# A change to a kernel

A Trainium2 kernel in raw Bass. Each change is traced through the code before it is run; then its result is given, and at the end why.

## The kernel

This version passes the check below. Parts that the changes do not touch are left out, as marked.

~~~python
from contextlib import ExitStack
import concourse.bass as bass
from concourse import mybir
F32 = mybir.dt.float32
F32R = mybir.dt.float32r
ACT = mybir.ActivationFunctionType
ALU = mybir.AluOpType
AX_X = mybir.AxisListType.X
P = 128
PASSES = ((0, 0), (0, 1), (1, 0))
V_S0, V_A0, V_B0, V_E1, V_E2, V_D3, V_C, V_SB1, V_SB2, NVEC = range(10)
def modulated_conv_kernel(nc, x, cond, weights, biases, mod_w, mod_b, out):
    B, C, L = x.shape
    LAYERS, _, _, K = weights.shape
    STYLE = cond.shape[1]
    PAIRS = B // 2
    HALF = L // 2
    SCALE2 = 1.0 / (C * K * K)
    SCALE = float(SCALE2 ** 0.5)
    EPS = 1e-8
    BP = B + 2
    XW = L + 12
    NXS = HALF + 6
    NJ = (HALF + 4) // 2
    NM = HALF - 2
    NR, NA, NH = 5, 4, 7
    EDGE = 3
    ctx = ExitStack()
    with ctx:
        def sb(name, shape, dt=F32):
            return ctx.enter_context(nc.sbuf_tensor(name, shape, dt))
        def ps(name, shape):
            return ctx.enter_context(nc.psum_tensor(name, shape, F32))
        def sem(name):
            return ctx.enter_context(nc.semaphore(name))
# ... lines 36 to 46 stand in the diff
        style2 = sb("style2", [P, LAYERS, B])
        wsq = sb("wsq", [C, LAYERS, C, K])
        wsum = sb("wsum", [C, LAYERS, C])
        wsumT = sb("wsumT", [C, LAYERS, 2, C])
        dt_ = sb("dt_", [P, LAYERS, B])
        dq = sb("dq", [P, LAYERS, B])
        dr = sb("dr", [P, LAYERS, B])
# ... lines 54 to 62 stand in the diff
        w0_hl = sb("w0_hl", [P, 2, 2, P], F32R)
        y_st = sb("y_st", [C, 6, C])
        z_st = sb("z_st", [P, 3, P])
        o_st = sb("o_st", [P, 3, C])
        xe = sb("xe", [C, 2, B, 8])
        xse = sb("xse", [C, 2, B, 8])
        x0e = sb("x0e", [C, 2, B, 7])
        ye = sb("ye", [P, 2, B, 6])
        ze = sb("ze", [P, 2, B, 5])
# ... lines 72 to 83 stand in the diff
        ot = per_slot(sb, "ot", [C, L])
        p_l0 = per_slot(ps, "p_l0", [P, 2, 512])
        p_out = per_slot(ps, "p_out", [P, 512])
        p_R = ps("p_R", [P, 512])
        p_H = ps("p_H", [P, 512])
# ... lines 89 to 102 stand in the diff
        xr_made = per_slot(sem, "xr_made")
        l0_done = per_slot(sem, "l0_done")
# ... lines 105 to 111 stand in the diff
        Hh_made = sem("Hh_made")
        Hl_made = sem("Hl_made")
        H_placed = per_slot(sem, "H_placed")
        main_done = per_slot(sem, "main_done")
        out_made = per_slot(sem, "out_made")
        edge_put = per_slot(sem, "edge_put")
        stored = per_slot(sem, "stored")
        def wait(eng, s, value):
            if not isinstance(value, int) or value > 0:
                eng.wait_ge(s, value)
        def col(v, n, lo=0, hi=P):
            return vec[lo:hi, v, bass.ds(n, 1)]
# ... lines 124 to 140 stand in the diff
                    pool.memset(H_st[s][rows, :, block, :].bitcast(F32), 0.0).then_inc(zeroed, 1)
                    count += 1
            pool.wait_ge(zeroed, count)
            pool.wait_ge(made["oe"], 1)
            def put_edges(p):
                for s in range(2):
                    wait(pool, stored[s], 16 * p)
                    n = p * 2 + s
                    pool.tensor_copy(ot[s][:, 0:EDGE], oe[:, bass.ds(n, 1), 0, :].rearrange("c a n -> c (a n)"))\
                        .then_inc(edge_put[s], 1)
                    pool.tensor_copy(ot[s][:, L - EDGE:L], oe[:, bass.ds(n, 1), 1, :].rearrange("c a n -> c (a n)"))\
                        .then_inc(edge_put[s], 1)
            put_edges(0)
            with pool.Fori(1, PAIRS) as p:
# ... lines 155 to 174 stand in the diff
                sp.dma_start(H_st[1][0:C, :, 0:NH, :].bitcast(F32), H_hl[C:P].bitcast(F32)).then_inc(H_placed[1], 16)
                sp.dma_start(H_st[1][C:P, :, 1:NH + 1, :].bitcast(F32), H_hl[C:P].bitcast(F32)).then_inc(H_placed[1], 16)
            def store(s, p):
                n = p * 2 + s
                wait(sp, out_made[s], 2 * (p + 1))
# ... lines 180 to 202 stand in the diff
            store(1, p)
            for s in range(2):
                store(s, PAIRS - 1)
            for s in range(2):
                sp.wait_ge(stored[s], 16 * PAIRS)
# ... lines 208 to 266 stand in the diff
                wait(pe, R_evac[0], p + 1)
                wait(pe, R_evac[1], p + 1)
                for c in range(3):
                    for s in range(2):
                        ins = pe.matmul(p_H[s * C:(s + 1) * C, c * C:(c + NR) * C], F_st[:, c, :],
                                        R_sb[s][:].rearrange("p a c -> p (a c)"), start=(c == 0), stop=(c == 2),
                                        skip_group_check=True)
                ins.then_inc(H_done, 1)
            def layer0(s, p):
                wait(pe, xl_made[s], p + 1)
                wait(pe, x0_evac[s], p)
                for bank in range(2):
                    for q, (a, b) in enumerate(PASSES):
                        for st in range(2):
                            e0 = bank * NJ + st
                            ins = pe.matmul(p_l0[s][:, bank, 0:NJ], w0_hl[:, a, st, :], xs[s][:, b, e0:e0 + NJ],
                                            start=(q == 0 and st == 0), stop=(q == 2 and st == 1))
                ins.then_inc(l0_done[s], 1)
            def main(s, p):
                if s == 0:
                    wait(pe, H_placed[0], 2 * (p + 1))
                else:
                    wait(pe, H_placed[1], 32 * (p + 1))
                wait(pe, x0l_made[s], p + 1)
                wait(pe, out_made[s], 2 * p)
                for q, (a, b) in enumerate(PASSES):
                    for t in range(4):
                        blk = NH - 1 - 2 * t
                        ins = pe.matmul(p_out[s][:, 0:NM],
# ... lines 296 to 333 stand in the diff
                compose_R(1, p + 1)
                layer0(0, p + 1)
# ... lines 336 to 356 stand in the diff
                act.activation(R_sb[s][:].rearrange("p a c -> p (a c)"), p_R[:, 0:NR * C], ACT.Copy,
                               scale=col(V_E1, p * 2 + s)).then_inc(R_evac[s], 1)
            def evac_x0(s, p):
                wait(act, l0_done[s], p + 1)
                wait(act, x0l_made[s], p)
                n = p * 2 + s
                act.activation(x0f[s][:], p_l0[s][:, :, 0:NJ], ACT.Identity, scale=col(V_A0, n),
                               bias=col(V_B0, n)).then_inc(x0_evac[s], 1)
            def evac_H(p):
                wait(act, H_done, p + 1)
                wait(act, H_placed[0], 2 * p)
# ... lines 368 to 411 stand in the diff
                if s2 is None:
                    step(dve.tensor_scalar(o, a, s1, None, op0), name)
                else:
# ... lines 415 to 498 stand in the diff
                wait(dve, x0_evac[s], p + 1)
                wait(dve, main_done[s], p)
                src = x0f[s][:].rearrange("p a j -> p (a j)")
# ... lines 502 to 508 stand in the diff
                                  H_hl[:, 0].bitcast(F32), ALU.subtract).then_inc(Hl_made, 1)
                dve.wait_ge(Hl_made, p + 1)
                wait(dve, main_done[0], p)
                for h in range(2):
                    dve.tensor_copy(H_st[0][h * C:(h + 1) * C, :, h:h + NH, :], H_hl[0:C].bitcast(F32))\
                       .then_inc(H_placed[0], 1)
            def finish(s, p):
                wait(dve, main_done[s], p + 1)
                wait(dve, xr_made[s], p + 1)
                wait(dve, stored[s], 16 * p)
                n = p * 2 + s
                k = NM - 1
                for h, (m0, c0) in enumerate(((1, EDGE + 1), (0, EDGE))):
                    cols = slice(c0, c0 + 2 * k - 1, 2)
# ... lines 523 to 585 stand in the diff
def kernel(**inputs):
    import numpy as _np
    import concourse.bacc as _bacc
# ... lines 589 to 601 left out
~~~

## The check

Each version is built for the chip and then run in the instruction-level simulator with its race detector on. The run must end, and the outputs must be finite and agree with the reference within bounds. A version can fail by a data race, a semaphore race, a deadlock, NaN or inf, wrong values, a read of memory that it has not written, or a refusal by the build. The simulator fills memory that was never written with NaN and refuses most reads of bytes that still belong to an earlier tile.

## Change 1, to the kernel above

~~~diff
--- before.py
+++ after.py
@@ -36,11 +36,12 @@
         def per_slot(make, name, *a):
             return [make(f"{name}{s}", *a) for s in range(2)]
         ident = sb("ident", [P, P])
-        wn = sb("wn", [P, LAYERS, C, K])
+        wn = sb("wn", [C, LAYERS, C, K])
         mwn = sb("mwn", [P, 2, STYLE])
         cn = sb("cn", [B, STYLE])
-        bias = sb("bias", [P, LAYERS])
-        mbias = sb("mbias", [P, LAYERS])
+        bn = sb("bn", [LAYERS, 2, C])
+        biases2 = sb("biases2", [P, 2, LAYERS])
+        mbias, bias = biases2[:, 0], biases2[:, 1]
         mwT = sb("mwT", [P, LAYERS, 2, C])
         cT = sb("cT", [P, B])
         style = sb("style", [P, LAYERS, B])
@@ -54,9 +55,10 @@
         da = sb("da", [P, LAYERS, B])
         dm = sb("dm", [P, LAYERS, B])
         vec = sb("vec", [P, NVEC, BP])
-        blur = sb("blur", [P, 2, 8, C])
+        blur = sb("blur", [C, 2, 8, C])
         F_st = sb("F_st", [P, 3, C])
         V_st = sb("V_st", [P, 2, P])
+        V_hl = sb("V_hl", [P, 2, 2, P], F32R)
         G_mv = sb("G_mv", [P, NA, C])
         w0T = sb("w0T", [P, K, C])
         w0_st = sb("w0_st", [P, 2, P])
@@ -72,12 +74,12 @@
         yc = sb("yc", [P, B])
         zc = sb("zc", [P, B])
         oe = sb("oe", [C, B, 2, EDGE])
-        xin = per_slot(sb, "xin", [P, XW])
+        xin = [per_slot(sb, f"xin{par}_", [P, XW]) for par in range(2)]
         xs = per_slot(sb, "xs", [P, 2, NXS], F32R)
         xr = per_slot(sb, "xr", [C, L])
         x0f = per_slot(sb, "x0f", [P, 2, NJ])
         x0 = per_slot(sb, "x0", [P, 2, 2 * NJ], F32R)
-        A_sb = per_slot(sb, "A_sb", [P, NA, C])
+        A_sb = per_slot(sb, "A_sb", [P, 2, NA, C], F32R)
         R_sb = per_slot(sb, "R_sb", [P, NR, C])
         H_hl = sb("H_hl", [P, 2, NH, C], F32R)
         H_st = per_slot(sb, "H_st", [P, 2, NH + 1, C], F32R)
@@ -89,14 +91,18 @@
         zeroed = sem("zeroed")
         ident_made = sem("ident_made")
         w_loaded = sem("w_loaded")
-        s_loaded = sem("s_loaded")
+        mw_loaded = sem("mw_loaded")
+        cond_loaded = sem("cond_loaded")
+        b_loaded = sem("b_loaded")
         e_loaded = sem("e_loaded")
         x_loaded = per_slot(sem, "x_loaded")
-        put = {n: sem(f"put_{n}") for n in ("styleT", "w02T", "wsumT", "style", "demod", "GT", "FT",
-                                            "x0e", "ye", "ze", "oe")}
-        made = {n: sem(f"made_{n}") for n in ("wsum", "styleT", "style2", "blur", "dt", "vec", "weights",
-                                              "xse", "x0e", "ye", "ze", "c", "oe")}
+        put = {n: sem(f"put_{n}") for n in ("styleT", "w0T", "w2T", "wsumT", "style", "demod", "GT", "FT",
+                                            "x0e", "ye", "ze", "oe", "zc", "oc")}
+        copied = {n: sem(f"copied_{n}") for n in ("styleT", "w0_st", "w0h", "G_mv", "F_st", "rest")}
+        made = {n: sem(f"made_{n}") for n in ("wsum", "wsumT", "style2", "blur", "dt", "s0", "vec", "V", "w0l", "y_st",
+                                              "zc", "xse", "x0e", "ye", "ze", "yc", "c", "oe")}
         dve_step = sem("dve_step")
+        act_step = sem("act_step")
         sqrt_done = sem("sqrt_done")
         xh_made = per_slot(sem, "xh_made")
         xl_made = per_slot(sem, "xl_made")
@@ -105,7 +111,8 @@
         x0_evac = per_slot(sem, "x0_evac")
         x0h_made = per_slot(sem, "x0h_made")
         x0l_made = per_slot(sem, "x0l_made")
-        A_made = per_slot(sem, "A_made")
+        Ah_made = per_slot(sem, "Ah_made")
+        Al_made = per_slot(sem, "Al_made")
         R_done = per_slot(sem, "R_done")
         R_evac = per_slot(sem, "R_evac")
         H_done = sem("H_done")
@@ -124,17 +131,17 @@
         block = ctx.enter_context(nc.Block())
         @block.gpsimd
         def _(pool):
-            for s in range(2):
-                pool.memset(xin[s][:, 0:2], 0.0).then_inc(zeroed, 1)
-                pool.memset(xin[s][:, L:XW], 0.0).then_inc(zeroed, 1)
-            pool.memset(xe[:], 0.0).then_inc(zeroed, 1)
+            for par in range(2):
+                for s in range(2):
+                    pool.memset(xin[par][s][:, 0:2], 0.0).then_inc(zeroed, 1)
+                    pool.memset(xin[par][s][:, L:XW], 0.0).then_inc(zeroed, 1)
             pool.memset(ident[:], 0.0).then_inc(zeroed, 1)
-            pool.wait_ge(zeroed, 6)
+            pool.wait_ge(zeroed, 9)
             pool.affine_select(out=ident[:], in_=ident[:], compare_op=ALU.not_equal, fill=1.0, base=0,
                                pattern=[[-1, P]], channel_multiplier=1).then_inc(ident_made, 1)
-            for t in (blur, V_st, w0_st, z_st, x0e, ye, ze, vec):
+            for t in (w0_st, V_st, vec, blur, xe, z_st, x0e, ye, ze):
                 pool.memset(t[:], 0.0).then_inc(zeroed, 1)
-            count = 14
+            count = 18
             for s in range(2):
                 for rows, block in ((slice(0, C), NH), (slice(C, P), 0)):
                     pool.wait_ge(zeroed, count)
@@ -155,20 +162,16 @@
                 put_edges(p)
         @block.sync
         def _(sp):
-            sp.dma_start(mwn[:], mod_w.rearrange("(t l) c s -> (l c) t s", t=2)).then_inc(s_loaded, 16)
-            sp.dma_start(cn[:], cond).then_inc(s_loaded, 16)
-            for h in range(2):
-                rows = slice(h * C, h * C + C)
-                sp.dma_start(wn[rows], weights.rearrange("l o i k -> o l i k")).then_inc(w_loaded, 16)
-                sp.dma_start(mbias[rows], mod_b.rearrange("l c -> c l"), allow_slow_non_contiguous=True).then_inc(s_loaded, 16)
-                sp.dma_start(bias[rows], biases.rearrange("l c -> c l"), allow_slow_non_contiguous=True).then_inc(s_loaded, 16)
-            def load(s, p):
+            sp.dma_start(wn[:], weights.rearrange("l o i k -> o l i k")).then_inc(w_loaded, 16)
+            sp.dma_start(mwn[:], mod_w.rearrange("(t l) c s -> (l c) t s", t=2)).then_inc(mw_loaded, 16)
+            sp.dma_start(cn[:], cond).then_inc(cond_loaded, 16)
+            def load(s, p, par):
                 n = p * 2 + s
-                wait(sp, xl_made[s], p)
-                wait(sp, xr_made[s], p)
+                wait(sp, xl_made[s], p - 1)
+                wait(sp, xr_made[s], p - 1)
                 src = x[bass.ds(n, 1), :, :].rearrange("a c l -> (a c) l")
-                sp.dma_start(xin[s][0:C, 2:2 + L], src).then_inc(x_loaded[s], 16)
-                sp.dma_start(xin[s][C:P, 1:1 + L], src).then_inc(x_loaded[s], 16)
+                sp.dma_start(xin[par][s][0:C, 2:2 + L], src).then_inc(x_loaded[s], 16)
+                sp.dma_start(xin[par][s][C:P, 1:1 + L], src).then_inc(x_loaded[s], 16)
             def place_H(p):
                 wait(sp, Hl_made, p + 1)
                 wait(sp, main_done[1], p)
@@ -180,23 +183,28 @@
                 wait(sp, edge_put[s], 2 * (p + 1))
                 dst = out[bass.ds(n, 1), :, :].rearrange("a c l -> (a c) l")
                 sp.dma_start(dst, ot[s][:]).then_inc(stored[s], 16)
-            sp.wait_ge(zeroed, 5)
-            load(0, 0)
-            load(1, 0)
+            sp.wait_ge(zeroed, 8)
+            load(0, 0, 0)
+            sp.dma_start(bn[:, 0, :], mod_b).then_inc(b_loaded, 16)
+            sp.dma_start(bn[:, 1, :], biases).then_inc(b_loaded, 16)
+            load(1, 0, 0)
+            load(0, 1, 1)
+            load(1, 1, 1)
+            sp.wait_ge(zeroed, 14)
             sp.dma_start(xe[:, 0, :, 1:8], x[:, :, 0:7].rearrange("b c n -> c b n")).then_inc(e_loaded, 16)
             sp.dma_start(xe[:, 1, :, 0:7], x[:, :, L - 7:L].rearrange("b c n -> c b n")).then_inc(e_loaded, 16)
             place_H(0)
-            load(0, 1)
-            load(1, 1)
-            def turn(p):
+            def turn(p, par):
+                load(0, p + 2, par)
                 store(0, p)
-                load(0, p + 2)
+                load(1, p + 2, par)
                 place_H(p + 1)
                 store(1, p)
-                load(1, p + 2)
-            turn(0)
-            with sp.Fori(1, PAIRS - 2) as p:
-                turn(p)
+            turn(0, 0)
+            turn(1, 1)
+            with sp.Fori(1, PAIRS // 2 - 1) as i:
+                turn(i * 2, 0)
+                turn(i * 2 + 1, 1)
             p = PAIRS - 2
             store(0, p)
             place_H(p + 1)
@@ -208,59 +216,69 @@
         @block.tensor
         def _(pe):
             pe.wait_ge(ident_made, 1)
-            pe.wait_ge(s_loaded, 16 * 6)
+            pe.wait_ge(w_loaded, 16)
+            def transpose_taps(bank, l):
+                for k in range(K):
+                    for h in range(2):
+                        ins = pe.matmul(bank[h * C:(h + 1) * C, k * C:(k + 1) * C], wn[:, l, :, k],
+                                        ident[0:C, 0:C], start=True, stop=True)
+                return ins
+            transpose_taps(p_out[0], 0).then_inc(put["w0T"], 1)
+            pe.wait_ge(mw_loaded, 16)
+            pe.wait_ge(cond_loaded, 16)
             for t in range(2):
                 pe.transpose(p_l0[0][:, 0, t * P:(t + 1) * P], mwn[:, t, :], ident[:])
             pe.transpose(p_l0[0][:, 0, 2 * P:2 * P + B], cn[:], ident[0:B, 0:B]).then_inc(put["styleT"], 1)
-            pe.wait_ge(w_loaded, 32)
-            for m, l in enumerate((0, 2)):
-                for k in range(K):
-                    c0 = (m * K + k) * C
-                    for h in range(2):
-                        src = wn[0:C, l, :, k]
-                        ins = pe.matmul(p_out[0][h * C:(h + 1) * C, c0:c0 + C], src, ident[0:C, 0:C],
-                                        start=True, stop=True)
-            ins.then_inc(put["w02T"], 1)
             pe.wait_ge(made["wsum"], 1)
             for l in range(LAYERS):
                 ins = pe.transpose(p_l0[1][0:C, 0, l * C:(l + 1) * C], wsum[:, l, :], ident[0:C, 0:C])
             ins.then_inc(put["wsumT"], 1)
-            pe.wait_ge(made["styleT"], 1)
+            pe.wait_ge(b_loaded, 32)
+            for j in range(2):
+                b0 = LAYERS * B + j * LAYERS
+                for h in range(2):
+                    pe.matmul(p_l0[0][h * C:(h + 1) * C, 1, b0:b0 + LAYERS], bn[:, j, :], ident[0:LAYERS, 0:LAYERS],
+                              start=True, stop=True)
+            pe.wait_ge(copied["styleT"], 1)
             for l in range(LAYERS):
                 ins = pe.matmul(p_l0[0][:, 1, l * B:(l + 1) * B], mwT[:, l].rearrange("p a c -> p (a c)"), cT[:],
                                 start=True, stop=True)
             ins.then_inc(put["style"], 1)
+            pe.wait_ge(made["blur"], 1)
+            for m in range(NA):
+                k0 = (NA - 1 - m) * C
+                pe.transpose(p_out[1][:, k0:k0 + C], blur[:, 1, 2 * m:2 * m + 2, :].rearrange("p t i -> p (t i)"),
+                             ident[0:C, 0:C])
+            for m in range(3):
+                k0 = (NA + m) * C
+                ins = pe.transpose(p_out[1][:, k0:k0 + C],
+                                   blur[:, 1, 2 * m + 1:2 * m + 3, :].rearrange("p t i -> p (t i)"),
+                                   ident[0:C, 0:C])
+            ins.then_inc(put["GT"], 1)
+            pe.wait_ge(made["wsumT"], 1)
             pe.wait_ge(made["style2"], 1)
             for l in range(LAYERS):
                 ins = pe.matmul(p_l0[1][:, 1, l * B:(l + 1) * B], wsumT[:, l].rearrange("p a c -> p (a c)"),
                                 style2[0:C, l, :], start=True, stop=True)
             ins.then_inc(put["demod"], 1)
-            pe.wait_ge(made["blur"], 1)
-            for m in range(NA):
-                k0 = (NA - 1 - m) * C
-                pe.transpose(p_out[1][:, k0:k0 + C], blur[0:C, 1, 2 * m:2 * m + 2, :].rearrange("p t i -> p (t i)"),
-                             ident[0:C, 0:C])
-            for m in range(3):
-                k0 = (NA + m) * C
-                ins = pe.transpose(p_out[1][:, k0:k0 + C],
-                                   blur[0:C, 1, 2 * m + 1:2 * m + 3, :].rearrange("p t i -> p (t i)"),
-                                   ident[0:C, 0:C])
-            ins.then_inc(put["GT"], 1)
             for m in range(3):
                 ins = pe.transpose(p_R[:, m * C:(m + 1) * C],
-                                   blur[0:C, 0, 2 * m + 1:2 * m + 3, :].rearrange("p t i -> p (t i)"),
+                                   blur[:, 0, 2 * m + 1:2 * m + 3, :].rearrange("p t i -> p (t i)"),
                                    ident[0:C, 0:C])
             ins.then_inc(put["FT"], 1)
+            transpose_taps(p_H, 2).then_inc(put["w2T"], 1)
             def compose_R(s, p):
-                wait(pe, A_made[s], p + 1)
+                wait(pe, Al_made[s], p + 1)
                 if s == 0:
                     wait(pe, R_evac[1], p)
                 else:
                     wait(pe, R_evac[0], p + 1)
-                for b in range(2):
-                    ins = pe.matmul(p_R[:, b * C:(b + NA) * C], V_st[:, b, :],
-                                    A_sb[s][:].rearrange("p a c -> p (a c)"), start=(b == 0), stop=(b == 1),
-                                    skip_group_check=True)
+                for q, (a, b) in enumerate(PASSES):
+                    for st in range(2):
+                        ins = pe.matmul(p_R[:, st * C:(st + NA) * C], V_hl[:, a, st, :],
+                                        A_sb[s][:, b].rearrange("p a c -> p (a c)"),
+                                        start=(q == 0 and st == 0), stop=(q == 2 and st == 1),
+                                        skip_group_check=True)
                 ins.then_inc(R_done[s], 1)
             def compose_H(p):
                 wait(pe, Hl_made, p)
@@ -296,38 +314,53 @@
                                         H_st[s][:, a, blk:blk + 2, :].rearrange("p a c -> p (a c)"),
                                         x0[s][:, b, t:t + NM], start=(q == 0 and t == 0), stop=(q == 2 and t == 3))
                 ins.then_inc(main_done[s], 1)
-            pe.wait_ge(made["weights"], 1)
+            pe.wait_ge(made["w0l"], 1)
+            pe.wait_ge(made["style2"], 1)
+            pe.wait_ge(copied["styleT"], 1)
+            layer0(0, 0)
+            pe.wait_ge(made["V"], 1)
+            pe.wait_ge(copied["F_st"], 1)
             compose_R(0, 0)
+            pe.wait_ge(made["dt"], 1)
+            layer0(1, 0)
             compose_R(1, 0)
-            layer0(0, 0)
+            pe.wait_ge(copied["rest"], 1)
+            pe.wait_ge(made["yc"], 1)
+            for k in range(3):
+                ins = pe.matmul(p_out[1][:, 0:B], z_st[:, k, :], yc[:], start=(k == 0), stop=(k == 2))
+            ins.then_inc(put["zc"], 1)
             compose_H(0)
-            layer0(1, 0)
-            pe.wait_ge(made["xse"], 1)
-            for k in range(K):
-                ins = pe.matmul(p_out[0][0:C, 0:2 * B * 6], w0T[0:C, k, :], xse[:, :, :, k:k + 6],
-                                start=(k == 0), stop=(k == K - 1))
-            ins.then_inc(put["x0e"], 1)
-            pe.wait_ge(made["x0e"], 1)
-            for k in range(K):
-                c = 4 - 2 * k
-                ins = pe.matmul(p_out[1][:, 0:2 * B * 5], y_st[:, c:c + 2, :].rearrange("p a c -> p (a c)"),
-                                x0e[:, :, :, k:k + 5], start=(k == 0), stop=(k == K - 1))
-            ins.then_inc(put["ye"], 1)
-            pe.wait_ge(made["ye"], 1)
-            nz = 2 * B * 4
+            pe.wait_ge(made["zc"], 1)
             for k in range(3):
-                pe.matmul(p_out[0][:, 0:nz], z_st[:, k, :], ye[:, :, :, k:k + 4], start=(k == 0), stop=(k == 2))
-            for k in range(3):
-                ins = pe.matmul(p_out[0][:, nz:nz + B], z_st[:, k, :], yc[:], start=(k == 0), stop=(k == 2))
-            ins.then_inc(put["ze"], 1)
-            pe.wait_ge(made["ze"], 1)
-            no = 2 * B * EDGE
-            for k in range(3):
-                pe.matmul(p_out[1][0:C, 0:no], o_st[:, k, :], ze[:, :, :, k:k + EDGE], start=(k == 0), stop=(k == 2))
-            for k in range(3):
-                ins = pe.matmul(p_out[1][0:C, no:no + B], o_st[:, k, :], zc[:], start=(k == 0), stop=(k == 2))
-            ins.then_inc(put["oe"], 1)
-            pe.wait_ge(made["oe"], 1)
+                ins = pe.matmul(p_out[1][0:C, 0:B], o_st[:, k, :], zc[:], start=(k == 0), stop=(k == 2))
+            ins.then_inc(put["oc"], 1)
+            p_e = p_l0[1][:, 0]
+            def edge_x0():
+                pe.wait_ge(made["xse"], 1)
+                pe.wait_ge(x0_evac[1], 1)
+                for k in range(K):
+                    ins = pe.matmul(p_e[0:C, 0:2 * B * 6], w0T[0:C, k, :], xse[:, :, :, k:k + 6],
+                                    start=(k == 0), stop=(k == K - 1))
+                ins.then_inc(put["x0e"], 1)
+            def edge_y():
+                pe.wait_ge(made["x0e"], 1)
+                for k in range(K):
+                    c = 4 - 2 * k
+                    ins = pe.matmul(p_e[:, 0:2 * B * 5], y_st[:, c:c + 2, :].rearrange("p a c -> p (a c)"),
+                                    x0e[:, :, :, k:k + 5], start=(k == 0), stop=(k == K - 1))
+                ins.then_inc(put["ye"], 1)
+            def edge_z():
+                pe.wait_ge(made["ye"], 1)
+                for k in range(3):
+                    ins = pe.matmul(p_e[:, 0:2 * B * 4], z_st[:, k, :], ye[:, :, :, k:k + 4],
+                                    start=(k == 0), stop=(k == 2))
+                ins.then_inc(put["ze"], 1)
+            def edge_out():
+                pe.wait_ge(made["ze"], 1)
+                for k in range(3):
+                    ins = pe.matmul(p_e[0:C, 0:2 * B * EDGE], o_st[:, k, :], ze[:, :, :, k:k + EDGE],
+                                    start=(k == 0), stop=(k == 2))
+                ins.then_inc(put["oe"], 1)
             def turn(p):
                 compose_R(0, p + 1)
                 main(0, p)
@@ -336,21 +369,54 @@
                 compose_H(p + 1)
                 main(1, p)
                 layer0(1, p + 1)
-            turn(0)
+            compose_R(0, 1)
+            edge_x0()
+            main(0, 0)
+            edge_y()
+            compose_R(1, 1)
+            layer0(0, 1)
+            edge_z()
+            compose_H(1)
+            pe.wait_ge(made["c"], 1)
+            main(1, 0)
+            edge_out()
+            pe.wait_ge(made["oe"], 1)
+            layer0(1, 1)
             with pe.Fori(1, PAIRS - 1) as p:
                 turn(p)
             main(0, PAIRS - 1)
             main(1, PAIRS - 1)
         @block.scalar
         def _(act):
-            act.wait_ge(made["dt"], 1)
-            act.activation(dq[:], dt_[:], ACT.Sqrt).then_inc(sqrt_done, 1)
-            act.wait_ge(made["vec"], 1)
-            def split_x(s, p):
+            def copy(o, a, signal=act_step):
+                act.activation(o, a, ACT.Copy).then_inc(signal, 1)
+            act.wait_ge(zeroed, 10)
+            act.wait_ge(put["w0T"], 1)
+            wT = p_out[0][:, 0:3 * C].rearrange("p (k c) -> p k c", c=C)
+            copy(w0_st[0:C, 0, 0:C], wT[0:C, 0])
+            copy(w0_st[C:P, 0, 0:C], wT[C:P, 1])
+            copy(w0_st[C:P, 0, C:P], wT[C:P, 0])
+            copy(w0_st[0:C, 1, 0:C], wT[0:C, 2])
+            copy(w0_st[0:C, 1, C:P], wT[0:C, 1])
+            copy(w0_st[C:P, 1, C:P], wT[C:P, 2], copied["w0_st"])
+            act.wait_ge(put["styleT"], 1)
+            copy(cT[:], p_l0[0][:, 0, 2 * P:2 * P + B])
+            for h in range(2):
+                copy(mwT[:, :, h, :], p_l0[0][:, 0, 0:2 * P].rearrange("p (l c) -> p l c", c=C),
+                     copied["styleT"] if h else act_step)
+            act.wait_ge(copied["w0_st"], 1)
+            copy(w0_hl[:, 0], w0_st[:], copied["w0h"])
+            act.wait_ge(put["GT"], 1)
+            act.activation(G_mv[:], p_out[1][:, 0:NA * C].rearrange("p (a c) -> p a c", c=C), ACT.Copy,
+                           scale=0.125).then_inc(copied["G_mv"], 1)
+            def split_x(s, p, par):
                 wait(act, x_loaded[s], 32 * (p + 1))
                 wait(act, l0_done[s], p)
-                act.activation(xs[s][:, 0, 0:NXS - 1], xin[s][:, 0:2 * NXS - 2:2], ACT.Copy,
+                act.activation(xs[s][:, 0, 0:NXS - 1], xin[par][s][:, 0:2 * NXS - 2:2], ACT.Copy,
                                scale=col(V_S0, p * 2 + s)).then_inc(xh_made[s], 1)
+            def make_A(s, p):
+                wait(act, R_done[s], p)
+                act.activation(A_sb[s][:, 0], G_mv[:], ACT.Copy, scale=col(V_E2, p * 2 + s)).then_inc(Ah_made[s], 1)
             def evac_R(s, p):
                 wait(act, R_done[s], p + 1)
                 wait(act, H_done, p)
@@ -368,44 +434,74 @@
                 wait(act, H_placed[1], 32 * p)
                 act.activation(H_hl[:, 0], p_H[:, 0:NH * C].rearrange("p (a c) -> p a c", c=C), ACT.Copy)\
                    .then_inc(Hh_made, 1)
-            def residual(s, p):
+            def residual(s, p, par):
                 wait(act, out_made[s], 2 * p)
-                act.activation(xr[s][:], xin[s][0:C, 2:2 + L], ACT.Identity, bias=col(V_C, p * 2 + s, 0, C))\
+                act.activation(xr[s][:], xin[par][s][0:C, 2:2 + L], ACT.Identity, bias=col(V_C, p * 2 + s, 0, C))\
                    .then_inc(xr_made[s], 1)
-            split_x(0, 0)
-            split_x(1, 0)
+            act.wait_ge(made["s0"], 1)
+            split_x(0, 0, 0)
+            act.wait_ge(made["dt"], 1)
+            act.activation(dq[:], dt_[:], ACT.Sqrt).then_inc(sqrt_done, 1)
+            split_x(1, 0, 0)
+            act.wait_ge(put["FT"], 1)
+            act.activation(F_st[:], p_R[:, 0:3 * C].rearrange("p (a c) -> p a c", c=C), ACT.Copy,
+                           scale=0.25).then_inc(copied["F_st"], 1)
+            act.wait_ge(made["vec"], 1)
+            act.wait_ge(copied["G_mv"], 1)
+            make_A(0, 0)
+            make_A(1, 0)
+            evac_x0(0, 0)
             evac_R(0, 0)
+            make_A(0, 1)
             evac_R(1, 0)
-            evac_x0(0, 0)
+            make_A(1, 1)
+            act.wait_ge(zeroed, 15)
+            act.wait_ge(put["w2T"], 1)
+            act.activation(o_st[:], p_out[1][:, NA * C:(NA + 3) * C].rearrange("p (a c) -> p a c", c=C), ACT.Copy,
+                           scale=0.125).then_inc(act_step, 1)
+            copy(w0T[:], wT)
+            w2T = p_H[:, 0:3 * C].rearrange("p (k c) -> p k c", c=C)
+            copy(z_st[C:P, 0, 0:C], w2T[C:P, 0])
+            copy(z_st[0:C, 1, 0:C], w2T[0:C, 1])
+            copy(z_st[0:C, 1, C:P], w2T[0:C, 0])
+            copy(z_st[C:P, 1, 0:C], w2T[C:P, 2])
+            copy(z_st[C:P, 1, C:P], w2T[C:P, 1])
+            copy(z_st[0:C, 2, C:P], w2T[0:C, 2], copied["rest"])
+            evac_x0(1, 0)
             evac_H(0)
-            evac_x0(1, 0)
             act.wait_ge(made["c"], 1)
-            residual(0, 0)
-            residual(1, 0)
-            def turn(p):
-                split_x(0, p + 1)
+            residual(0, 0, 0)
+            residual(1, 0, 0)
+            def turn(p, par):
+                split_x(0, p + 1, 1 - par)
                 evac_R(0, p + 1)
-                split_x(1, p + 1)
+                make_A(0, p + 2)
+                split_x(1, p + 1, 1 - par)
                 evac_R(1, p + 1)
-                residual(0, p + 1)
+                make_A(1, p + 2)
+                residual(0, p + 1, 1 - par)
                 evac_x0(0, p + 1)
                 evac_H(p + 1)
+                residual(1, p + 1, 1 - par)
                 evac_x0(1, p + 1)
-                residual(1, p + 1)
-            turn(0)
-            with act.Fori(1, PAIRS - 1) as p:
-                turn(p)
+            turn(0, 0)
+            with act.Fori(0, PAIRS // 2 - 1) as i:
+                turn(i * 2 + 1, 1)
+                turn(i * 2 + 2, 0)
         @block.vector
         def _(dve):
             n_step = [0]
             def step(ins, name=None):
                 if name:
                     ins.then_inc(made[name], 1)
-                    dve.wait_ge(made[name], 1)
+                    last[0] = (made[name], 1)
                 else:
                     n_step[0] += 1
                     ins.then_inc(dve_step, 1)
-                    dve.wait_ge(dve_step, n_step[0])
+                    last[0] = (dve_step, n_step[0])
+            last = [None]
+            def then():
+                dve.wait_ge(*last[0])
             def tt(o, a, b, op, name=None):
                 step(dve.tensor_tensor(o, a, b, op), name)
             def ts(o, a, s1, s2=None, op0=ALU.mult, op1=ALU.bypass, name=None):
@@ -415,84 +511,55 @@
                     step(dve.tensor_scalar(o, a, s1, s2, op0, op1), name)
             def stt(o, a, s1, b, op0, op1, name=None):
                 step(dve.scalar_tensor_tensor(out=o, in0=a, scalar=s1, in1=b, op0=op0, op1=op1), name)
-            dve.wait_ge(w_loaded, 32)
-            tt(wsq[:], wn[0:C], wn[0:C], ALU.mult)
+            dve.wait_ge(w_loaded, 16)
+            tt(wsq[:], wn[:], wn[:], ALU.mult)
+            then()
             step(dve.tensor_reduce(wsum[:], wsq[:], AX_X, ALU.add), "wsum")
-            dve.wait_ge(put["styleT"], 1)
-            for h in range(2):
-                ts(mwT[:, :, h, :], p_l0[0][:, 0, 0:2 * P].rearrange("p (l c) -> p l c", c=C), 1.0)
-            ts(cT[:], p_l0[0][:, 0, 2 * P:2 * P + B], 1.0, name="styleT")
+            dve.wait_ge(zeroed, 13)
+            w = [wn[:, 1:4:2, :, k] for k in range(K)]
+            u = [blur[:, :, c + 1, :] for c in range(6)]
+            stt(u[1], w[0], 3.0, w[1], ALU.mult, ALU.add)
+            stt(u[4], w[2], 3.0, w[1], ALU.mult, ALU.add)
+            ts(u[0], w[0], 1.0)
+            ts(u[5], w[2], 1.0)
+            then()
+            stt(u[2], w[1], 2.0, u[1], ALU.mult, ALU.add)
+            stt(u[3], w[1], 2.0, u[4], ALU.mult, ALU.add)
+            then()
+            tt(u[2], u[2], w[2], ALU.add)
+            tt(u[3], u[3], w[0], ALU.add, "blur")
             dve.wait_ge(put["wsumT"], 1)
             for h in range(2):
-                ts(wsumT[:, :, h, :], p_l0[1][0:C, 0, 0:LAYERS * C].rearrange("p (l c) -> p l c", c=C), 1.0)
-            dve.wait_ge(s_loaded, 16 * 6)
+                ts(wsumT[:, :, h, :], p_l0[1][0:C, 0, 0:LAYERS * C].rearrange("p (l c) -> p l c", c=C), 1.0,
+                   name="wsumT" if h else None)
             dve.wait_ge(put["style"], 1)
+            ts(biases2[:].rearrange("p j l -> p (j l)"), p_l0[0][:, 1, LAYERS * B:LAYERS * (B + 2)], 1.0)
+            then()
             tt(style[:], p_l0[0][:, 1, 0:LAYERS * B].rearrange("p (l b) -> p l b", b=B),
-               mbias[:].unsqueeze(2).to_broadcast([P, LAYERS, B]), ALU.add)
+               mbias.unsqueeze(2).to_broadcast([P, LAYERS, B]), ALU.add)
+            then()
             tt(style2[:], style[:], style[:], ALU.mult, "style2")
-            dve.wait_ge(zeroed, 18)
-            w = [wn[:, 1:4:2, :, k] for k in range(K)]
-            u = [blur[:, :, c + 1, :] for c in range(6)]
-            ts(u[0], w[0], 1.0)
-            ts(u[5], w[2], 1.0)
-            stt(u[1], w[0], 3.0, w[1], ALU.mult, ALU.add)
-            stt(u[4], w[2], 3.0, w[1], ALU.mult, ALU.add)
-            stt(u[2], w[1], 2.0, u[1], ALU.mult, ALU.add)
-            stt(u[3], w[1], 2.0, u[4], ALU.mult, ALU.add)
-            tt(u[2], u[2], w[2], ALU.add)
-            tt(u[3], u[3], w[0], ALU.add, "blur")
+            dve.wait_ge(zeroed, 12)
+            ts(vec[:, V_S0, 0:B], style[:, 0, :], 1.0, name="s0")
+            ts(vec[:, V_B0, 0:B], style[:, 1, :], 1.0)
+            tt(vec[:, V_E1, 0:B], style[:, 2, :], style[:, 1, :], ALU.mult)
+            ts(vec[:, V_SB1, 0:B], style[:, 2, :], bias[:, 1:2])
+            ts(vec[:, V_SB2, 0:B], style[:, 3, :], bias[:, 2:3])
             dve.wait_ge(put["demod"], 1)
             ts(dt_[:], p_l0[1][:, 1, 0:LAYERS * B].rearrange("p (l b) -> p l b", b=B), SCALE2, EPS,
                ALU.mult, ALU.add, "dt")
+            dve.wait_ge(copied["w0h"], 1)
+            tt(w0_hl[:, 1], w0_st[:], w0_hl[:, 0].bitcast(F32), ALU.subtract, "w0l")
             dve.wait_ge(sqrt_done, 1)
             step(dve.reciprocal(dr[:], dq[:]))
-            tt(da[:], dr[:], dr[:], ALU.mult)
-            tt(da[:], da[:], dt_[:], ALU.mult)
-            ts(da[:], da[:], -0.5 * SCALE, 1.5 * SCALE, ALU.mult, ALU.add)
-            tt(dm[:], dr[:], da[:], ALU.mult)
-            ts(vec[:, V_S0, 0:B], style[:, 0, :], 1.0)
-            tt(vec[:, V_A0, 0:B], dm[:, 1, :], dm[:, 0, :], ALU.mult)
-            ts(vec[:, V_B0, 0:B], dm[:, 1, :], bias[:, 0:1])
-            tt(vec[:, V_E1, 0:B], style[:, 2, :], style[:, 1, :], ALU.mult)
-            tt(vec[:, V_E2, 0:B], style[:, 3, :], dm[:, 2, :], ALU.mult)
-            ts(vec[:, V_D3, 0:B], dm[:, 3, :], 1.0)
-            ts(vec[:, V_SB1, 0:B], style[:, 2, :], bias[:, 1:2])
-            ts(vec[:, V_SB2, 0:B], style[:, 3, :], bias[:, 2:3], name="vec")
-            ts(y_st[:], blur[0:C, 0, 1:7, :], 0.25)
-            V = [wn[:, 2, :, K - 1 - b] for b in range(K)]
-            ts(V_st[0:C, 0, 0:C], V[0][0:C], 1.0)
-            ts(V_st[C:P, 0, 0:C], V[1][C:P], 1.0)
-            ts(V_st[C:P, 0, C:P], V[0][C:P], 1.0)
-            ts(V_st[0:C, 1, 0:C], V[2][0:C], 1.0)
-            ts(V_st[0:C, 1, C:P], V[1][0:C], 1.0)
-            ts(V_st[C:P, 1, C:P], V[2][C:P], 1.0)
-            dve.wait_ge(put["GT"], 1)
-            ts(G_mv[:], p_out[1][:, 0:NA * C].rearrange("p (a c) -> p a c", c=C), 0.125)
-            ts(o_st[:], p_out[1][:, NA * C:(NA + 3) * C].rearrange("p (a c) -> p a c", c=C), 0.125)
-            dve.wait_ge(put["FT"], 1)
-            ts(F_st[:], p_R[:, 0:3 * C].rearrange("p (a c) -> p a c", c=C), 0.25)
-            wT = p_out[0][:, 0:6 * C].rearrange("p (l k c) -> p l k c", l=2, c=C)
-            ts(w0T[:], wT[:, 0], 1.0)
-            ts(w0_st[0:C, 0, 0:C], wT[0:C, 0, 0], 1.0)
-            ts(w0_st[C:P, 0, 0:C], wT[C:P, 0, 1], 1.0)
-            ts(w0_st[C:P, 0, C:P], wT[C:P, 0, 0], 1.0)
-            ts(w0_st[0:C, 1, 0:C], wT[0:C, 0, 2], 1.0)
-            ts(w0_st[0:C, 1, C:P], wT[0:C, 0, 1], 1.0)
-            ts(w0_st[C:P, 1, C:P], wT[C:P, 0, 2], 1.0)
-            ts(z_st[C:P, 0, 0:C], wT[C:P, 1, 0], 1.0)
-            ts(z_st[0:C, 1, 0:C], wT[0:C, 1, 1], 1.0)
-            ts(z_st[0:C, 1, C:P], wT[0:C, 1, 0], 1.0)
-            ts(z_st[C:P, 1, 0:C], wT[C:P, 1, 2], 1.0)
-            ts(z_st[C:P, 1, C:P], wT[C:P, 1, 1], 1.0)
-            ts(z_st[0:C, 2, C:P], wT[0:C, 1, 2], 1.0)
-            ts(w0_hl[:, 0], w0_st[:], 1.0)
-            tt(w0_hl[:, 1], w0_st[:], w0_hl[:, 0].bitcast(F32), ALU.subtract, "weights")
             def make_A(s, p):
-                wait(dve, R_done[s], p)
-                dve.tensor_scalar(A_sb[s][:], G_mv[:], col(V_E2, p * 2 + s), None, ALU.mult).then_inc(A_made[s], 1)
-            def split_x(s, p):
+                wait(dve, Ah_made[s], p + 1)
+                dve.scalar_tensor_tensor(out=A_sb[s][:, 1], in0=G_mv[:], scalar=col(V_E2, p * 2 + s),
+                                         in1=A_sb[s][:, 0].bitcast(F32), op0=ALU.mult, op1=ALU.subtract)\
+                    .then_inc(Al_made[s], 1)
+            def split_x(s, p, par):
                 wait(dve, xh_made[s], p + 1)
-                dve.scalar_tensor_tensor(out=xs[s][:, 1, 0:NXS - 1], in0=xin[s][:, 0:2 * NXS - 2:2],
+                dve.scalar_tensor_tensor(out=xs[s][:, 1, 0:NXS - 1], in0=xin[par][s][:, 0:2 * NXS - 2:2],
                                          scalar=col(V_S0, p * 2 + s), in1=xs[s][:, 0, 0:NXS - 1].bitcast(F32),
                                          op0=ALU.mult, op1=ALU.subtract).then_inc(xl_made[s], 1)
             def split_x0(s, p):
@@ -502,7 +569,7 @@
                 dve.tensor_copy(x0[s][:, 0, :], src).then_inc(x0h_made[s], 1)
                 dve.wait_ge(x0h_made[s], p + 1)
                 dve.tensor_tensor(x0[s][:, 1, :], src, x0[s][:, 0, :].bitcast(F32), ALU.subtract)\
-                   .then_inc(x0l_made[s], 1)
+                    .then_inc(x0l_made[s], 1)
             def evac_H(p):
                 wait(dve, Hh_made, p + 1)
                 dve.tensor_tensor(H_hl[:, 1], p_H[:, 0:NH * C].rearrange("p (a c) -> p a c", c=C),
@@ -523,63 +590,118 @@
                     dve.scalar_tensor_tensor(out=ot[s][:, cols], in0=p_out[s][h * C:(h + 1) * C, m0:m0 + k],
                                              scalar=col(V_D3, n, h * C, (h + 1) * C), in1=xr[s][:, cols],
                                              op0=ALU.mult, op1=ALU.add).then_inc(out_made[s], 1)
-            for s in range(2):
-                make_A(s, 0)
-                split_x(s, 0)
-            for s in range(2):
-                make_A(s, 1)
+            split_x(0, 0, 0)
+            then()
+            tt(da[:], dr[:], dr[:], ALU.mult)
+            then()
+            tt(da[:], da[:], dt_[:], ALU.mult)
+            then()
+            ts(da[:], da[:], -0.5 * SCALE, 1.5 * SCALE, ALU.mult, ALU.add)
+            then()
+            tt(dm[:], dr[:], da[:], ALU.mult)
+            then()
+            tt(vec[:, V_E2, 0:B], style[:, 3, :], dm[:, 2, :], ALU.mult)
+            tt(vec[:, V_A0, 0:B], dm[:, 1, :], dm[:, 0, :], ALU.mult)
+            ts(vec[:, V_B0, 0:B], dm[:, 1, :], bias[:, 0:1])
+            ts(vec[:, V_D3, 0:B], dm[:, 3, :], 1.0, name="vec")
+            V = [wn[:, 2, :, K - 1 - b] for b in range(K)]
+            ts(V_st[0:C, 0, 0:C], V[0], 1.0)
+            ts(V_st[C:P, 0, 0:C], V[1], 1.0)
+            ts(V_st[C:P, 0, C:P], V[0], 1.0)
+            ts(V_st[0:C, 1, 0:C], V[2], 1.0)
+            ts(V_st[0:C, 1, C:P], V[1], 1.0)
+            ts(V_st[C:P, 1, C:P], V[2], 1.0)
+            then()
+            ts(V_hl[:, 0], V_st[:], 1.0)
+            then()
+            tt(V_hl[:, 1], V_st[:], V_hl[:, 0].bitcast(F32), ALU.subtract, "V")
+            make_A(0, 0)
+            split_x(1, 0, 0)
+            make_A(1, 0)
+            ts(yc[:], vec[:, V_SB1, 0:B], 2.0, name="yc")
+            ts(y_st[:], blur[:, 0, 1:7, :], 0.25, name="y_st")
             split_x0(0, 0)
-            evac_H(0)
-            split_x0(1, 0)
+            make_A(0, 1)
+            make_A(1, 1)
             def bc(v, rows, width):
                 return vec[rows, v, 0:B].unsqueeze(2).to_broadcast([rows.stop - rows.start, B, width])
             lo, all_ = slice(0, C), slice(0, P)
+            dve.wait_ge(put["zc"], 1)
+            tt(zc[:], p_out[1][:, 0:B], vec[:, V_E2, 0:B], ALU.mult)
+            then()
+            tt(zc[:], zc[:], vec[:, V_SB2, 0:B], ALU.add, "zc")
+            split_x0(1, 0)
+            evac_H(0)
+            dve.wait_ge(put["oc"], 1)
+            tt(vec[0:C, V_C, 0:B], p_out[1][0:C, 0:B], vec[0:C, V_D3, 0:B], ALU.mult)
+            then()
+            ts(vec[0:C, V_C, 0:B], vec[0:C, V_C, 0:B], bias[0:C, 3:4], op0=ALU.add, name="c")
             dve.wait_ge(e_loaded, 32)
             for side in range(2):
                 tt(xse[:, side], xe[:, side], bc(V_S0, lo, 8), ALU.mult, "xse" if side else None)
-            ts(yc[:], vec[:, V_SB1, 0:B], 2.0)
             def edge(dst, src, rows, width, scale, offset, name, times=1.0):
+                d = [dst[:, side, :, 1 - side:1 - side + width] for side in range(2)]
                 for side in range(2):
-                    first = 1 - side
-                    d = dst[:, side, :, first:first + width]
                     a = src[rows, side * B * width:(side + 1) * B * width].rearrange("p (b n) -> p b n", n=width)
-                    tt(d, a, bc(scale, rows, width), ALU.mult)
-                    stt(d, bc(offset, rows, width), times, d, ALU.mult, ALU.add,
+                    tt(d[side], a, bc(scale, rows, width), ALU.mult)
+                then()
+                for side in range(2):
+                    stt(d[side], bc(offset, rows, width), times, d[side], ALU.mult, ALU.add,
                         name if side and name else None)
-            dve.wait_ge(put["x0e"], 1)
-            edge(x0e, p_out[0], lo, 6, V_A0, V_B0, "x0e")
-            dve.wait_ge(put["ye"], 1)
-            edge(ye, p_out[1], all_, 5, V_E1, V_SB1, None, 2.0)
-            stt(ye[0:C, 0, :, 1], vec[0:C, V_SB1, 0:B], -0.25, ye[0:C, 0, :, 1], ALU.mult, ALU.add)
-            stt(ye[C:P, 1, :, 4], vec[C:P, V_SB1, 0:B], -0.25, ye[C:P, 1, :, 4], ALU.mult, ALU.add, "ye")
-            dve.wait_ge(put["ze"], 1)
-            tt(zc[:], p_out[0][:, 2 * B * 4:2 * B * 4 + B], vec[:, V_E2, 0:B], ALU.mult)
-            tt(zc[:], zc[:], vec[:, V_SB2, 0:B], ALU.add)
-            edge(ze, p_out[0], all_, 4, V_E2, V_SB2, "ze")
-            dve.wait_ge(put["oe"], 1)
-            no = 2 * B * EDGE
-            tt(vec[0:C, V_C, 0:B], p_out[1][0:C, no:no + B], vec[0:C, V_D3, 0:B], ALU.mult)
-            ts(vec[0:C, V_C, 0:B], vec[0:C, V_C, 0:B], bias[0:C, 3:4], op0=ALU.add, name="c")
-            for side in range(2):
-                a = p_out[1][0:C, side * B * EDGE:(side + 1) * B * EDGE].rearrange("p (b n) -> p b n", n=EDGE)
-                d = oe[:, :, side, :]
-                tt(d, a, bc(V_D3, lo, EDGE), ALU.mult)
-                ts(d, d, bias[0:C, 3:4], op0=ALU.add)
-                first = 4 if side else 1
-                tt(d, d, xe[:, side, :, first:first + EDGE], ALU.add, "oe" if side else None)
-            def turn(p):
-                split_x(0, p + 1)
+            p_e = p_l0[1][:, 0]
+            def edge_x0():
+                dve.wait_ge(put["x0e"], 1)
+                edge(x0e, p_e, lo, 6, V_A0, V_B0, "x0e")
+            def edge_y():
+                dve.wait_ge(put["ye"], 1)
+                edge(ye, p_e, all_, 5, V_E1, V_SB1, None, 2.0)
+                then()
+                stt(ye[0:C, 0, :, 1], vec[0:C, V_SB1, 0:B], -0.25, ye[0:C, 0, :, 1], ALU.mult, ALU.add)
+                stt(ye[C:P, 1, :, 4], vec[C:P, V_SB1, 0:B], -0.25, ye[C:P, 1, :, 4], ALU.mult, ALU.add, "ye")
+            def edge_z():
+                dve.wait_ge(put["ze"], 1)
+                edge(ze, p_e, all_, 4, V_E2, V_SB2, "ze")
+            def edge_out():
+                dve.wait_ge(put["oe"], 1)
+                for op in range(3):
+                    for side in range(2):
+                        d = oe[:, :, side, :]
+                        if op == 0:
+                            a = p_e[0:C, side * B * EDGE:(side + 1) * B * EDGE]
+                            tt(d, a.rearrange("p (b n) -> p b n", n=EDGE), bc(V_D3, lo, EDGE), ALU.mult)
+                        elif op == 1:
+                            ts(d, d, bias[0:C, 3:4], op0=ALU.add)
+                        else:
+                            first = 4 if side else 1
+                            tt(d, d, xe[:, side, :, first:first + EDGE], ALU.add, "oe" if side else None)
+                    if op < 2:
+                        then()
+            def turn(p, par):
+                split_x(0, p + 1, 1 - par)
+                split_x(1, p + 1, 1 - par)
                 make_A(0, p + 2)
                 finish(0, p)
-                split_x(1, p + 1)
                 make_A(1, p + 2)
                 split_x0(0, p + 1)
                 evac_H(p + 1)
                 finish(1, p)
                 split_x0(1, p + 1)
-            turn(0)
-            with dve.Fori(1, PAIRS - 1) as p:
-                turn(p)
+            split_x(0, 1, 1)
+            split_x(1, 1, 1)
+            edge_x0()
+            make_A(0, 2)
+            finish(0, 0)
+            edge_y()
+            make_A(1, 2)
+            split_x0(0, 1)
+            edge_z()
+            evac_H(1)
+            finish(1, 0)
+            edge_out()
+            split_x0(1, 1)
+            with dve.Fori(0, PAIRS // 2 - 1) as i:
+                turn(i * 2 + 1, 1)
+                turn(i * 2 + 2, 0)
             finish(0, PAIRS - 1)
             finish(1, PAIRS - 1)
 _INS = ["x", "cond_512", "L0_cond_weights", "L0_cond_biases", "L0_cond_mod_w", "L0_cond_mod_b"]
~~~

### Trace

1. Hunks, in order.
- Buffers: `wn` shrinks to C rows. `bn`, `biases2`, `V_hl` are new. `blur` takes C rows, `xin` becomes `xin[par][s]`, `A_sb` gains a high/low axis.
- Semaphores: `s_loaded` splits into `mw_loaded`, `cond_loaded`, `b_loaded`. `copied`, `act_step`, `Ah_made`, `Al_made` are new. `x_loaded` stays one per slot.
- Pool: eight `xin` memsets, a new memset order, `count = 18`.
- SP: `load(s, p, par)` waits on `p - 1`, and loads run two pairs ahead.
- PE: taps go to `p_out[0]` and `p_H`, edges to `p_l0[1]` bank 0, and the three-pass R uses `V_hl` and `A_sb`.
- ACT: takes over some evacuations and the high halves of `w0_hl` and `A_sb`.
- DVE: `step` no longer waits, `then()` does. The constant `zeroed` wait is split.

2. Is every relaxed DVE dependency closed by a `then()`? `wsq` to `wsum` has one. `u[1]`, `u[4]` precede a `then()` before `u[2]`, `u[3]`, with another before the final adds. `biases2`, `style`, `style2` are separated. The chain `dr`, `da`, `dm`, `vec` has one at each link. `V_st`, `V_hl` high and `V_hl` low are separated. In `edge`, both products precede a `then()`. VectorE is a strict FIFO, so the last step's increment covers its predecessors. These close.

3. PSUM reuse. `layer0(0, 0)` overwrites `p_l0[0]` after `copied["styleT"]` (bank 0) and `made["style2"]` (bank 1). `layer0(1, 0)` follows `made["dt"]`. `compose_R(0, 0)` follows `copied["F_st"]`. The z constants enter `p_out[1]`, and `compose_H(0)` enters `p_H`, after `copied["rest"]`. `edge_x0` waits `x0_evac[1]`; `layer0(1, 1)` waits `made["oe"]`. `main(1, 0)` waits `made["c"]`. No bank conflict appears.

4. Deadlock on the first trip? DVE's `split_x(1, 1)` needs ACT past `evac_R(0, 1)`, hence PE's `compose_R(0, 1)`, which needs `Al_made[0]` = 2, given by `make_A(0, 1)` earlier, and `R_evac[1]` = 1. `edge_x0` comes next on both engines. ACT's `residual(1, 1)` needs `out_made[1]` = 2 from `finish(1, 0)`, ahead of DVE's `split_x0(1, 1)`. SP's `store(0, 0)` needs `edge_put`, so `made["oe"]`, which DVE reaches without needing `stored`. No cycle. The Fori over i runs turns 1, 2 and so on to PAIRS-2, matching SP's parity.

5. Input loads, first trip, slot 0. SP issues `load(0, 0, 0)`: two DMAs, each `.then_inc(x_loaded[s], 16)`. Then `load(0, 1, 1)`: its guards are `wait(sp, xl_made[s], p - 1)` and `wait(sp, xr_made[s], p - 1)`, value 0, and the helper emits nothing for 0. Only the bias loads and `load(1, 0, 0)`, issued without waits, stand between. So four DMAs, worth 64, are in flight on `x_loaded[0]`.

ACT runs `wait(act, x_loaded[s], 32 * (p + 1))` with p = 0: value 32. Does anything make the first 32 belong to pair 0? Both pairs go through SP's queue, but the Trainium skill's DMA page says completion is not FIFO per issuing engine: each transfer spreads over up to 16 engines that finish independently. It also warns that two DMAs in flight sharing one semaphore can fill each other's count, and asks for one semaphore per in-flight slot. Here the slots are `xin[0][0]` and `xin[1][0]`, and the semaphore is one. Thus 32 can be met by increments of pair 1, while `xin[0][0]` has not fully landed. No line closes this.

6. Middle trip. `load(0, p + 2, par)` waits `xl_made[0]` ≥ p + 1, meaning pair p has been split. Pair p + 1's load may still be in flight, while ACT waits for 32(p + 2). Increments of pair p + 2 can again stand in, so the fault repeats. In the old code the wait was `xl_made[s]` ≥ p, so each load began only after the preceding one was consumed; the count was then unambiguous. The change removed exactly that property. The last trip loads nothing new.

7. The other DMA counts: `w_loaded` 16, `mw_loaded` 16, `cond_loaded` 16, `b_loaded` 32 and `e_loaded` 32 are each full totals, so those close. `H_placed[1]` is reissued only after `main_done[1]`; `stored` is waited before the next `finish`.

8. The `zeroed` counts. Eight `xin` memsets, `ident` 9, then `w0_st` 10, `V_st` 11, `vec` 12, `blur` 13, `xe` 14, `z_st` 15, `x0e` 16, `ye` 17, `ze` 18, and four `H_st` memsets to 22. Consumers wait: SP 8 and 14, ACT 10 and 15, DVE 13 and 12. Those cover the first six tensors. Who waits for 16 to 22? Only Pool itself.

Formerly DVE's `dve.wait_ge(zeroed, 18)` covered all: 6 + 8 + 4 = 18. It is gone. DVE's `edge(x0e, ...)` follows only `put["x0e"]`, whose chain reaches at most 15. `main(0, 0)` reads blocks 6 and 7 of `H_st[0]`; block 7, rows 0 to C, comes from Pool's memset alone. Its waits are `H_placed[0]`, `x0l_made` and `out_made`, none of which depends on 19. `edge_put` comes too late, since it first gates the store. So the `x0e`, `ye`, `ze` and `H_st` memsets are unordered with DVE writes and PE reads: a second fault, a data race, although the time gap is long.

9. Operands. `V_hl` and `A_sb` are F32R on both sides of the matmul, like `w0_hl` with `xs`. `bn` has LAYERS rows against `ident[0:LAYERS, 0:LAYERS]`. No GpSimd access to PSUM appears. The total of SBUF cannot be formed, as L and B are not printed, so no space finding is made.

10. Weighing. Two faults stand. The shared `x_loaded[s]`, with two pairs in flight, is met at ACT's first `split_x(0, 0, 0)`, early in the run, and is a wait that different DMAs' increments can satisfy. The missing wait for `zeroed` 16 to 22 is met later, at `edge_x0` and `main(0, 0)`, and would show as a data race. The forecast is a semaphore race first; should same-queue DMAs be held ordered, the data race would be what remains.

Verdict before the run: it fails with a semaphore race (chance of passing: 8 in 100).

### Result

The version failed with a semaphore race.

~~~text
SemaphoreRace: Activation (I-673) waits for semaphore $107 x_loaded0 >= 32, which can be met by SP (I-137) (incremented it to 16), SP (I-138) (incremented it to 32) and also by SP (I-143) (incremented it to 48), SP (I-144) (incremented it to 64): on hardware the wait may pass after either.
~~~

## Trying a fix

Steps 5 and 6 found this: I-137 and I-138 are `load(0, 0, 0)`, I-143 and I-144 `load(0, 1, 1)`, and I-673 is ACT's wait for 32. Each parity needs its own semaphore and count. Step 8's unwaited `zeroed` 16 to 22 is mended too.

~~~diff
--- before.py
+++ after.py
@@ -96,5 +96,5 @@
         b_loaded = sem("b_loaded")
         e_loaded = sem("e_loaded")
-        x_loaded = per_slot(sem, "x_loaded")
+        x_loaded = [per_slot(sem, f"x_loaded{par}_") for par in range(2)]
         put = {n: sem(f"put_{n}") for n in ("styleT", "w0T", "w2T", "wsumT", "style", "demod", "GT", "FT",
                                             "x0e", "ye", "ze", "oe", "zc", "oc")}
@@ -171,6 +171,6 @@
                 wait(sp, xr_made[s], p - 1)
                 src = x[bass.ds(n, 1), :, :].rearrange("a c l -> (a c) l")
-                sp.dma_start(xin[par][s][0:C, 2:2 + L], src).then_inc(x_loaded[s], 16)
-                sp.dma_start(xin[par][s][C:P, 1:1 + L], src).then_inc(x_loaded[s], 16)
+                sp.dma_start(xin[par][s][0:C, 2:2 + L], src).then_inc(x_loaded[par][s], 16)
+                sp.dma_start(xin[par][s][C:P, 1:1 + L], src).then_inc(x_loaded[par][s], 16)
             def place_H(p):
                 wait(sp, Hl_made, p + 1)
@@ -411,5 +411,5 @@
                            scale=0.125).then_inc(copied["G_mv"], 1)
             def split_x(s, p, par):
-                wait(act, x_loaded[s], 32 * (p + 1))
+                wait(act, x_loaded[par][s], 16 * (p + 2 - par))
                 wait(act, l0_done[s], p)
                 act.activation(xs[s][:, 0, 0:NXS - 1], xin[par][s][:, 0:2 * NXS - 2:2], ACT.Copy,
@@ -627,4 +627,5 @@
                 return vec[rows, v, 0:B].unsqueeze(2).to_broadcast([rows.stop - rows.start, B, width])
             lo, all_ = slice(0, C), slice(0, P)
+            dve.wait_ge(zeroed, 22)
             dve.wait_ge(put["zc"], 1)
             tt(zc[:], p_out[1][:, 0:B], vec[:, V_E2, 0:B], ALU.mult)
~~~

Pairs 0 and 1 wait for 32, pairs 2 and 3 for 64, each on its parity's semaphore. The load of pair p + 2 follows `xl_made[s]` ≥ p + 1, hence ACT's wait for pair p. DVE's wait for 22 precedes `evac_H(0)` and every edge, and reaches PE through `H_placed[0]`. Pool gets to 22 without waiting for DVE, so no deadlock arises. Two more semaphores are used. A further hidden race is the remaining risk. Chance of passing: 84 in 100.

The patched version passed the check.

The run confirms that the two edits together pass; the version was not run on a chip. The patch cures the fault and keeps the two-pair prefetch. The wait for 22 was not tested alone, so its need is argued, not proven. It also holds DVE's `zc` product, which needs none of those memsets. By the code, PE before `main(0, 0)` for 22, with DVE before `edge_x0()` for 18, would serve as well. The try says that each parity needs its own semaphore, which is too strict: on the shared semaphore, holding the load of the next pair until ACT's wait for the present one has passed would also remove the race, at the cost of the prefetch.

## Why change 1 failed

The rule comes from the DMA page: one semaphore per in-flight slot, because completion is not FIFO per issuing engine. In the kernel before change 1, the waits at `p` started a load only after its predecessor was consumed.

A chip would be exposed too: the DMA page reports stale partitions on trn2 from two in-flight DMAs sharing a semaphore. This kernel on a chip: not run.

The trace in hindsight. The forecast was right, and step 5 decided it. Step 6 correctly finds the same ambiguity in later trips; its closing sentence holds for SP's stores after the loop, but the last trip of SP's `Fori` still loads pair `PAIRS - 1`. The recount of `zeroed` in step 8 holds: 8, 9, then 10 to 18, and 22 after `H_st`.

Step 8's second fault is not named by the message, and no run tested it alone: the patched version mends it together with the first. Step 9 left the SBUF total open because L and B are not printed; the patched version, with the same buffers, settles that by passing.

To carry over. When a change lets DMAs run further ahead, check every wait for a count on their semaphore, in the loop as well as before it. An increment that the wait does not count is safe if it is ordered after the wait, or after the increments that the wait counts; otherwise it can stand in for one of them. A semaphore per buffer is one way to keep such increments out of the count.
